# A change to a kernel

A Trainium2 kernel in Tile. Each change is traced through the code before it is run; then its result is given, and at the end why.

## The kernel

This version passes the check below. Parts that the changes do not touch are left out, as marked.

~~~python
from contextlib import ExitStack
import numpy as np
import concourse.bass as bass
import concourse.tile as tile
from concourse import mybir
from concourse.masks import make_identity
from concourse._compat import with_exitstack
F32 = mybir.dt.float32
AF = mybir.ActivationFunctionType
ALU = mybir.AluOpType
AX = mybir.AxisListType
PSUM = bass.MemoryType.PSUM
DRAM = bass.MemoryType.DRAM
B, H, W, C = 8, 56, 56, 192
NT = H * W
HC = 96
TT = 392
NTT = NT // TT
# ... lines 19 to 24 left out
HEADS, HD, WN = 6, 32, 49
C2 = 384
EXP = 768
NPAIR = H // 2
NB = NPAIR + 3
ZP = 2 * W + 1
WS = 64
OP = 2 * WS
# ... lines 33 to 38 stand in the diff
_VECS = [
# ... lines 40 to 46 stand in the diff
NV = 0
for _n, _k in _VECS:
    VOFF[_n] = NV
    NV += _k
def _reversed(ap):
    dims = [list(d) for d in ap.ap]
    step, num = dims[-1]
    return bass.AP(ap.tensor, ap.offset + (num - 1) * step, dims[:-1] + [[-step, num]])
@with_exitstack
def kernel_body(ctx: ExitStack, tc: tile.TileContext, a: dict, out: bass.AP):
    nc = tc.nc
    nimg = a["x"].shape[0]
    const = ctx.enter_context(tc.tile_pool(name="const", bufs=1))
    dram = ctx.enter_context(tc.tile_pool(name="dram", bufs=1, space=DRAM))
    def load_image(b):
        t = big.tile([HC, 2, NT], F32, tag="big", name=f"x_{b}")
# ... lines 63 to 65 left out
    def load_halves(pool, src, name):
        t = pool.tile([128, 3, NH], F32, name=name)
        for s in range(2):
            nc.sync.dma_start(
                t[64 * s:64 * s + 64], src.rearrange("(j p) n -> p j n", p=64)[:, :, s * NH:(s + 1) * NH]
            )
        return t
    def resident(name, eng=nc.sync, pool=const):
        t = pool.tile(list(a[name].shape), F32, name=name + "_sb", bufs=1)
        eng.dma_start(t, a[name])
        return t
    vecs = resident("vecs")
    gmath = resident("gmath")
    def vec(name, i=0, rows=128):
        o = VOFF[name] + i
        return vecs[0:rows, o:o + 1]
    ident = const.tile([128, 128], F32, name="ident")
    make_identity(nc, ident)
    ones = const.tile([128, 128], F32, name="ones")
# ... lines 85 to 92 stand in the diff
    nc.gpsimd.memset(eps6, 1e-6)
    lsb = const.tile([128, 3], F32, name="lsb")
    nc.vector.tensor_tensor(
        lsb, vecs[:, VOFF["b1"]:VOFF["b1"] + 3], vecs[:, VOFF["ls"]:VOFF["ls"] + 3], ALU.mult
    )
    toep = [dram.tile([NSUB, 64, W, 64], F32, name=f"toep{i}") for i in range(2)]
    qvw = [dram.tile([NSUB, W, H, 64], F32, name=f"qvw{b}") for b in range(nimg)]
    qvh = [dram.tile([NSUB, NT, 64], F32, name=f"qvh{b}") for b in range(nimg)]
    x1 = [dram.tile([C, NT], F32, name=f"x1_{b}") for b in range(nimg)]
    bmask = dram.tile([8, 128, 3 * 4 * 2 * WN], F32, name="bmask")
# ... lines 103 to 108 stand in the diff
        mv = pool.tile([HC, 2, 2], F32, name="gn_mv")
        for k in range(2):
            for t in range(NTT):
                nc.vector.bn_stats(st[:, k, t, :], x[:, k, bass.ts(t, TT)])
            nc.vector.bn_aggr(mv[:, k, :], st[:, k].rearrange("p t s -> p (t s)"))
        gm = psum.tile([HC, 2], F32, name="gn_ps", tag="gn_ps", bufs=1)
        nc.tensor.matmul(gm, gmat, mv[:, :, 0], start=True, stop=True)
        mean = pool.tile([HC, 2], F32, name="gn_mean")
        nc.vector.tensor_copy(mean, gm)
        d = pool.tile([HC, 2], F32, name="gn_d")
        nc.vector.tensor_tensor(d, mv[:, :, 0], mean, ALU.subtract)
        nc.vector.tensor_tensor(d, d, d, ALU.mult)
        nc.vector.tensor_tensor(d, d, mv[:, :, 1], ALU.add)
        gv = psum.tile([HC, 2], F32, name="gn_ps2", tag="gn_ps", bufs=1)
        nc.tensor.matmul(gv, gmat, d, start=True, stop=True)
        sc = pool.tile([HC, 2], F32, name="gn_sc")
        nc.scalar.activation(sc, gv, AF.Sqrt, bias=eps5[0:HC])
        nc.vector.reciprocal(sc, sc)
# ... lines 127 to 153 stand in the diff
        vps = psum.tile([128, 2, 512], F32, name="ln_var", tag="ln_var", bufs=1)
        for t in range(NTT):
            g, j = divmod(t, 2)
            xs = X[:, :, bass.ts(t, TT)]
            mp = psum.tile([P, TT], F32, name="ln_mean", tag="ln_b", bufs=2)
            for k in range(NC):
                nc.tensor.matmul(mp, mean_w, X[:, k, bass.ts(t, TT)], start=(k == 0), stop=(k == NC - 1))
            nc.vector.tensor_tensor(xs, xs, mp.unsqueeze(1).to_broadcast([P, NC, TT]), ALU.subtract)
            sq = pool.tile([P, NC, TT], F32, name="ln_sq", bufs=2)
            nc.scalar.activation(sq, xs, AF.Square)
            for k in range(NC):
                nc.tensor.matmul(
                    vps[32 * g:32 * g + 32, j, 0:TT], mean_w[:, 0:32], sq[:, k, :],
                    start=(k == 0), stop=(k == NC - 1),
                )
        rs = pool.tile([128, 2, TT], F32, name="ln_rs", bufs=1)
        nc.scalar.activation(rs, vps[:, :, 0:TT], AF.Sqrt, bias=eps)
        nc.vector.reciprocal(rs, rs)
        for t in range(NTT):
            g, j = divmod(t, 2)
            xs = X[:, :, bass.ts(t, TT)]
            bp = psum.tile([P, TT], F32, name="ln_rstd", tag="ln_b", bufs=2)
            nc.tensor.matmul(
# ... lines 177 to 182 stand in the diff
        nc.scalar.dma_start(pos, a["pos"])
        wsT = pool.tile([32, 2, 3, 32], F32, name="wsT", bufs=1)
        nc.scalar.dma_start(wsT, a["wsT"])
        woT = pool.tile([32, 2, D1], F32, name="woT", bufs=1)
        nc.scalar.dma_start(woT, a["woT"])
        so = VOFF["slope"]
        pw = pool.tile([128, 5, 56], F32, name="pw", bufs=1)
# ... lines 190 to 201 left out
        dec = pool.tile([128, 5, 111], F32, name="dec", bufs=1)
        nc.vector.tensor_copy(dec[:, :, 55:111], pw)
        nc.vector.tensor_copy(_reversed(dec[:, :, 0:55]), pw[:, :, 1:56])
        for i in range(2):
# ... lines 206 to 208 left out
            for l in range(3):
                nc.vector.tensor_scalar_max(h, h, 0.0)
                ps = psum.tile([128, 2, 512], F32, name="hps", tag="qv")
# ... lines 212 to 237 left out
    def build_bias_mask(psum):
        with tc.tile_pool(name="bm", bufs=2) as pool:
            rev = pool.tile([WN, WN], F32, name="rev", bufs=1)
# ... lines 241 to 256 left out
            for g in range(8):
                mk = pool.tile([128, 4, WN], F32, name="mk")
                nc.gpsimd.memset(mk, 0.0)
                for r in range(2):
                    nc.gpsimd.dma_start(mk[64 * r:64 * r + WN], mask[g, r])
                bm = pool.tile([128, 3, 4, 2, WN], F32, name="bmt")
                for h in range(HEADS):
                    nc.vector.tensor_tensor(
# ... lines 265 to 271 stand in the diff
        gn_stats_halves(x, pool, psum, sc, sh)
# ... lines 273 to 278 stand in the diff
                ns = slice(n * D1 // 2, (n + 1) * D1 // 2)
                ps = [psum.tile([2 * W, 2, 512], F32, name=f"qv{s}", tag="qv") for s in range(2)]
                for which in range(2):
                    for j in range(3):
                        for s in range(2):
                            nc.tensor.matmul(
                                ps[s][:, which, 0:D1 // 2], xn[64 * s:64 * s + 64, j, bass.ts(i, 2 * W)],
                                w_qv[64 * s:64 * s + 64, j, which, ns], start=(j == 0), stop=(j == 2),
                            )
                for s in range(2):
                    act = pool.tile([2 * W, 2, D1 // 2], F32, name="act", bufs=4)
                    nc.vector.tensor_tensor(act, ps[s][:, :, 0:D1 // 2], b_qv[:, :, ns], ALU.add)
                    nc.scalar.activation(act, act, AF.Silu)
                    nc.vector.tensor_tensor(qv[:, s, ns], act[:, 0], act[:, 1], ALU.mult)
            for s in range(2):
                h0 = H // 2 * s + 2 * i
                nc.sync.dma_start(
                    qvh[b][:, h0 * W:(h0 + 2) * W].rearrange("s t d -> t s d"),
                    qv[:, s].rearrange("t (s d) -> t s d", d=64),
                )
                for r in range(2):
                    nc.sync.dma_start(
# ... lines 301 to 308 stand in the diff
        xn = pool.tile([128, 3, NH], F32, name="xn0", bufs=1)
        for j in range(3):
            nc.vector.tensor_scalar(
                xn[:, j], x[:, j], scsh[:, b, 0, j:j + 1], scsh[:, b, 1, j:j + 1], ALU.mult, ALU.add
            )
        for g, (chunks, subs) in enumerate(PASSES):
# ... lines 315 to 318 left out
            for t, s in enumerate(subs):
# ... lines 320 to 325 left out
                for d0 in range(0, nd, 8):
# ... lines 327 to 333 left out
                    dst = o[0:rows, :, nd * t + d0:nd * t + d0 + 8]
                    src = op[0:rows].rearrange("p d h -> p h d")
# ... lines 336 to 344 left out
                    ps = psum.tile([128, 2, 512], F32, name="pj", bufs=1)
# ... lines 346 to 380 left out
    def layer1(x, b):
        with ExitStack() as st:
            pool = st.enter_context(tc.tile_pool(name=f"l1_{b}", bufs=2))
            xn = big.tile([HC, 2, NT], F32, tag="big", name=f"xn1_{b}")
            with tc.tile_pool(name=f"l1a_{b}", bufs=2, space=PSUM) as psum:
# ... lines 386 to 389 left out
            psum = st.enter_context(tc.tile_pool(name=f"l1p_{b}", bufs=2, space=PSUM))
# ... lines 391 to 399 left out
            for g in range(8):
                bm = pool.tile([128, 3, 8 * WN], F32, name="bm")
# ... lines 402 to 455 left out
                mx = pool.tile([128, 24], F32, name="mx")
# ... lines 457 to 464 left out
                for i in range(6):
                    tp = psum.tile([WN, 4, 128], F32, name="et_ps", tag="et")
# ... lines 467 to 486 left out
                for k in range(2):
                    ps = psum.tile([HC, 7, W], F32, name="pr", tag="mm")
                    pf = ps.rearrange("p h w -> p (h w)")
                    for m in range(2):
                        nc.tensor.matmul(
                            pf, w_proj[:, m, k * HC:(k + 1) * HC], oa[:, m].rearrange("p h w -> p (h w)"),
                            start=(m == 0), stop=(m == 1),
                        )
                    for dr, sr, dcol, scol in rolled(g):
                        xs = xo[:, k, sr, scol]
# ... lines 497 to 608 stand in the diff
            pool = st.enter_context(tc.tile_pool(name="cv", bufs=2))
            psum = st.enter_context(tc.tile_pool(name="cvp", bufs=3, space=PSUM))
            for g in range(C // CG):
                cs = slice(g * CG, g * CG + CG)
                wt = pool.tile([ZP, CG, BAND], F32, name="wt")
                for r in range(2):
                    nc.sync.dma_start(
                        wt[r * W:(r + 1) * W],
                        bass.AP(band.tensor, band.offset + (2 * g * CG + r) * BL, [[1, W], [2 * BL, CG], [1, BAND]]),
                    )
                nc.sync.dma_start(wt[2 * W:ZP].rearrange("p c n -> p (c n)"), row[g:g + 1])
                zc = pool.tile([ZP, nimg, CG, NB], F32, name="zc")
# ... lines 621 to 623 left out
                yc = pool.tile([OP, nimg, CG, NPAIR], F32, name="yc")
                for c4 in range(0, CG, 4):
                    ps = psum.tile([OP, 2, 512], F32, name="cps")
                    for i in range(4):
                        dst = ps[:, i // 2, 256 * (i % 2):256 * (i % 2) + nimg * NPAIR]
# ... lines 629 to 634 left out
                    for j in range(2):
                        src = ps[:, j].rearrange("p (i z) -> p i z", i=2)[:, :, 0:nimg * NPAIR]
                        src = src.rearrange("p i (b n) -> p b i n", n=NPAIR)
                        dst = yc[:, :, c4 + 2 * j:c4 + 2 * j + 2]
                        if j == 0:
                            nc.vector.tensor_copy(dst, src)
                        else:
                            nc.scalar.copy(dst, src)
                for b in range(nimg):
                    nc.sync.dma_start(yd[b][:, cs], yc[:, b])
    def layer3_out(b, pool, psum):
# ... lines 646 to 668 stand in the diff
            yt = pool.tile([OP, 4, 3, 2, 64], F32, name="yt3")
            for i in range(ni):
                for s in range(2):
                    n = PH * s + i0 + i
                    nc.vector.tensor_scalar(
                        yt[:, i, :, s], yl[:, :, n].rearrange("p (j c) -> p j c", j=3),
                        rs[:, n:n + 1], mr[:, n:n + 1], ALU.mult, ALU.add,
                    )
            for j in range(3):
                tp = psum.tile([128, 4, OP], F32, name="tp3")
# ... lines 679 to 682 left out
                src = tp[:, 0:ni].rearrange("p i (s w) -> p i s w", s=2)
                dims = [list(z) for z in src.ap]
                src = bass.AP(
# ... lines 686 to 688 left out
                dst = y[:, j, 2 * W * i0:2 * W * (i0 + ni)].rearrange("p (i s w) -> p i s w", s=2, w=W)
                nc.scalar.activation(dst, src, AF.Identity, bias=vec("be3", j), scale=vec("g3", j))
        for t in range(NTH):
            ts = bass.ts(t, TT)
            hid = pool.tile([128, 6, 2, TT], F32, name="hid")
            for m in range(6):
                ps = psum.tile([128, 2, 512], F32, name="ph")
# ... lines 696 to 702 left out
            for j in range(3):
                ps = psum.tile([128, TT], F32, name="po3")
# ... lines 705 to 712 left out
                xs = x[:, j, ts]
                nc.vector.tensor_tensor(xs, xs, z, ALU.add)
            for s in range(2):
                o0 = s * NH + t * TT
                nc.sync.dma_start(
                    out[b].rearrange("(j p) n -> p j n", p=64)[:, :, o0:o0 + TT], x[64 * s:64 * s + 64, :, ts]
                )
    scsh = const.tile([128, nimg, 2, 3], F32, name="scsh")
    with ExitStack() as st:
        pool = st.enter_context(tc.tile_pool(name="qv", bufs=2))
        psum = st.enter_context(tc.tile_pool(name="qvp", bufs=4, space=PSUM))
        w_qv = resident("w_qv", nc.scalar, pool)
# ... lines 725 to 739 stand in the diff
        pool = st.enter_context(tc.tile_pool(name="mix", bufs=2))
        psum = st.enter_context(tc.tile_pool(name="mixp", bufs=2, space=PSUM))
        w_p = resident("w_p", nc.gpsimd, pool)
        w_o = resident("w_o", nc.gpsimd, pool)
        ops = [psum.tile([128, 8, H], F32, name=f"op{k}", bufs=1) for k in range(2)]
        for op in ops:
            nc.vector.memset(op, 0.0)
        for b in range(nimg):
            layer0_mix(b, pool, psum, ops, w_p, w_o)
# ... lines 749 to 768 stand in the diff
        w1 = resident("w1", nc.gpsimd, pool)
        for b in range(nimg):
            layer3_out(b, pool, psum)
def _lay_out(inp):
    f = {k: np.asarray(v) for k, v in inp.items()}
    def cols(v, p, n):
        o = np.zeros((128, n), np.float32)
        v = np.concatenate([v, np.zeros(p * n - v.size, np.float32)])
        o[:p] = v.reshape(n, p).T
        return o
    def both(v):
        return np.tile(v.reshape(3, 64).T, (2, 1))
    l0 = lambda n: f["L0_conv_" + n]
    l1 = lambda n: f["L1_conv_" + n]
    l2 = lambda n: f["L2_conv_" + n]
    l3 = lambda n: f["L3_conv_" + n]
    v = {
        "p_b": cols(l0("p_b"), 128, 5), "slope": cols(l0("slope").reshape(-1)[DPERM], 128, 5),
        "bo1": cols(l0("t1_bo")[DPERM], 128, 5), "bo2": cols(l0("t2_bo")[DPERM], 128, 5), "o_b": both(l0("o_b")),
# ... lines 788 to 796 stand in the diff
    for i in (1, 2):
        v[f"m{i}_w0"] = cols(l0(f"t{i}_w0").reshape(-1), 32, 1)
        v[f"m{i}_b0"] = cols(l0(f"t{i}_b0"), 32, 1)
        v[f"m{i}_bs"] = cols(l0(f"t{i}_bs").reshape(-1), 32, 3)
    band = np.zeros((C, 2, BL), np.float32)
    for r in range(2):
        for n in range(8):
            i = 2 * (n // 2) + r - n % 2
            if 0 <= i < 7:
                at = BAND - 1 - WS * n
# ... lines 807 to 812 stand in the diff
    w_o = np.concatenate([l0("o_w").T, np.zeros((64, C), np.float32)])
    twice = lambda w: np.tile(w.reshape((3, 64) + w.shape[1:]).swapaxes(0, 1), (2,) + (1,) * w.ndim)
    group = np.arange(C) // 6
    gmath = np.where(group[:, None] == group, 1.0 / 12.0, 0.0).reshape(3, 64, 3, 64).transpose(1, 0, 2, 3)
    return {k: np.ascontiguousarray(z) for k, z in {
        "band": band, "band_b": band_b.reshape(C // CG, -1),
        "x": f["x"].reshape(-1, 2, NH, 3, 64).transpose(0, 1, 4, 3, 2).reshape(-1, 128, 3, NH),
        "vecs": np.concatenate([v[n] for n, _ in _VECS], axis=1),
        "gmat": np.kron(np.eye(16), np.full((6, 6), 1.0 / 6.0)).astype(np.float32),
        "pos": np.broadcast_to(np.where(lag >= 0, lag, -56 - lag), (32, 111)).astype(np.float32),
        "rev49": np.eye(WN, dtype=np.float32)[::-1],
        "gmath": np.tile(gmath, (2, 1, 1, 2)).astype(np.float32),
        "w_p": twice(l0("p_w").T), "w_qv": twice(np.stack([l0("q_w").T[:, DPERM], l0("v_w").T[:, DPERM]], axis=1)),
        "b_qv": np.concatenate([l0("q_b")[DPERM], l0("v_b")[DPERM]]),
        "w_o": blocks(w_o),
        "wsT": np.stack([l0("t1_ws"), l0("t2_ws")]).transpose(3, 0, 1, 2),
# ... lines 829 to 835 stand in the diff
    import concourse.bacc as _bacc
    from concourse.bass_utils import run_bass_kernel_spmd as _run
    nc = _bacc.Bacc("TRN2", target_bir_lowering=False, num_devices=1)
    laid = _lay_out(inputs)
    arrays, args = {}, {}
    for name, v in laid.items():
        arrays[f"in_{name}_dram"] = v
        args[name] = nc.dram_tensor(f"in_{name}_dram", v.shape, F32, kind="ExternalInput").ap()
# ... lines 844 to 849 left out
~~~

## The check

Each version is built for the chip and then run in the instruction-level simulator with its race detector on. The run must end, and the outputs must be finite and agree with the reference within bounds. A version can fail by a data race, a semaphore race, a deadlock, NaN or inf, wrong values, a read of memory that it has not written, or a refusal by the build. The simulator fills memory that was never written with NaN and refuses most reads of bytes that still belong to an earlier tile. Tile gives a tile its slot at its first write; tiles of one tag take their slots in the order in which the code first writes them, while other ready work may be reordered; a deadlock over slots is found when the kernel is built.

## Change 1, to the kernel above

~~~diff
--- before.py
+++ after.py
@@ -33,6 +33,10 @@
 BAND = 4 * OP
 BL = BAND + 56
 CG = 16
+P2 = NPAIR + 1
+R2 = P2 + 1
+CG2 = 16
+BL2 = 3 * 128
 NH = NT // 2
 NTH = NH // TT
 PH = NPAIR // 2
@@ -40,7 +44,7 @@
     ("p_b", 5), ("slope", 5), ("bo1", 5), ("bo2", 5), ("o_b", 3),
     ("m1_w0", 1), ("m1_b0", 1), ("m1_bs", 3), ("m2_w0", 1), ("m2_b0", 1), ("m2_bs", 3),
     ("g1", 2), ("be1", 2), ("bq", 2), ("bk", 2), ("bpr", 2),
-    ("b_in", 3), ("cw", 27), ("g2", 3), ("be2", 3), ("b_out", 2),
+    ("g2", 3), ("be2", 3), ("b_out", 3),
     ("g3", 3), ("be3", 3), ("b0", 6), ("b1", 3), ("ls", 3),
 ]
 VOFF = {}
@@ -85,8 +89,6 @@
     nc.gpsimd.memset(ones, 1.0)
     mean192 = const.tile([HC, HC], F32, name="mean192")
     nc.gpsimd.memset(mean192, 1.0 / C)
-    mean384 = const.tile([128, 128], F32, name="mean384")
-    nc.gpsimd.memset(mean384, 1.0 / C2)
     eps5 = const.tile([128, 1], F32, name="eps5")
     nc.gpsimd.memset(eps5, 1e-5)
     eps6 = const.tile([128, 1], F32, name="eps6")
@@ -103,6 +105,9 @@
     zd = [dram.tile([2 * W, C, NB], F32, name=f"zd{b}") for b in range(nimg)]
     yd = [dram.tile([OP, C, NPAIR], F32, name=f"yd{b}") for b in range(nimg)]
     ones_d = dram.tile([1, nimg * CG * NB], F32, name="ones_d")
+    x2 = [dram.tile([C, NT], F32, name=f"x2_{b}") for b in range(nimg)]
+    pd = [dram.tile([128, C2, P2], F32, name=f"pd{b}") for b in range(nimg)]
+    md = [dram.tile([2 * W, C2, NPAIR], F32, name=f"md{b}") for b in range(nimg)]
     xd = [dram.tile([C, NT], F32, name=f"xd{b}") for b in range(nimg)]
     def gn_stats(x, pool, psum):
         st = pool.tile([HC, 2, NTT, 6], F32, name="gn_st")
@@ -127,27 +132,35 @@
         sh = pool.tile([HC, 2], F32, name="gn_sh")
         nc.vector.scalar_tensor_tensor(sh, mean, -1.0, sc, ALU.mult, ALU.mult)
         return sc, sh
-    def gn_stats_halves(x, pool, psum, sc, sh):
-        st = pool.tile([128, 3, NTH, 6], F32, name="gh_st")
+    def gn_stats_halves(x, pool, psum, sc, sh, ptag="qv"):
+        n = x.shape[2]
+        nt = -(-n // 512)
+        st = pool.tile([128, 3, nt, 6], F32, name="gh_st")
         mv = pool.tile([128, 3, 2], F32, name="gh_mv")
         for j in range(3):
-            for t in range(NTH):
-                nc.vector.bn_stats(st[:, j, t, :], x[:, j, bass.ts(t, TT)])
+            for t in range(nt):
+                nc.vector.bn_stats(st[:, j, t, :], x[:, j, bass.ts(t, n // nt)])
             nc.vector.bn_aggr(mv[:, j, :], st[:, j].rearrange("p t s -> p (t s)"))
         def over_groups(v, name):
-            ps = psum.tile([128, 2, 512], F32, name=name, tag="qv")[:, 0, 0:3]
+            ps = psum.tile([128, 2, 512], F32, name=name, tag=ptag)[:, 0, 0:3]
             for j in range(3):
                 ks = [k for k in range(3) if abs(j - k) < 2]
                 for k in ks:
                     nc.tensor.matmul(ps[:, j:j + 1], gmath[:, k, j, :], v[:, k:k + 1], start=(k == ks[0]), stop=(k == ks[-1]))
             return ps
         mean = pool.tile([128, 3], F32, name="gh_mean")
-        nc.vector.tensor_copy(mean, over_groups(mv[:, :, 0], "gh_m"))
+        nc.vector.tensor_scalar(mean, over_groups(mv[:, :, 0], "gh_m"), n / NH, None, ALU.mult)
         d = pool.tile([128, 3], F32, name="gh_d")
         nc.vector.tensor_tensor(d, mv[:, :, 0], mean, ALU.subtract)
         nc.vector.tensor_tensor(d, d, d, ALU.mult)
         nc.vector.tensor_tensor(d, d, mv[:, :, 1], ALU.add)
-        nc.scalar.activation(sc, over_groups(d, "gh_v"), AF.Sqrt, bias=eps5)
+        if n == NH:
+            nc.scalar.activation(sc, over_groups(d, "gh_v"), AF.Sqrt, bias=eps5)
+        else:
+            z = pool.tile([128, 3], F32, name="gh_z")
+            nc.vector.scalar_tensor_tensor(z, mean, 1.0 - n / NH, mean, ALU.mult, ALU.mult)
+            nc.vector.scalar_tensor_tensor(z, over_groups(d, "gh_v"), n / NH, z, ALU.mult, ALU.add)
+            nc.scalar.activation(sc, z, AF.Sqrt, bias=eps5)
         nc.vector.reciprocal(sc, sc)
         nc.vector.scalar_tensor_tensor(sh, mean, -1.0, sc, ALU.mult, ALU.mult)
     def center_and_scale(X, P, NC, mean_w, eps, pool, psum):
@@ -177,6 +190,25 @@
                 bp, ones[32 * g:32 * g + 1, 0:P], rs[32 * g:32 * g + 1, j, :], start=True, stop=True
             )
             nc.vector.tensor_tensor(xs, xs, bp.unsqueeze(1).to_broadcast([P, NC, TT]), ALU.mult)
+    def ln_rows(yl, P, nch, eps, pool):
+        st = pool.tile([P, NPAIR, 6], F32, name="ln_st")
+        for n in range(NPAIR):
+            nc.vector.bn_stats(st[:, n], yl[:, :, n])
+        mean = pool.tile([P, NPAIR], F32, name="ln_mean")
+        nc.vector.tensor_tensor(mean, st[:, :, 1], st[:, :, 4], ALU.add)
+        d = pool.tile([P, NPAIR], F32, name="ln_d")
+        nc.vector.tensor_tensor(d, st[:, :, 1], st[:, :, 4], ALU.subtract)
+        nc.vector.tensor_tensor(d, d, d, ALU.mult)
+        var = pool.tile([P, NPAIR], F32, name="ln_var")
+        nc.vector.tensor_tensor(var, st[:, :, 2], st[:, :, 5], ALU.add)
+        nc.vector.tensor_scalar(var, var, 1.0 / nch, None, ALU.mult)
+        nc.vector.scalar_tensor_tensor(var, d, 0.25, var, ALU.mult, ALU.add)
+        rs = pool.tile([P, NPAIR], F32, name="ln_rs")
+        nc.scalar.activation(rs, var, AF.Sqrt, bias=eps[0:P])
+        nc.vector.reciprocal(rs, rs)
+        mr = pool.tile([P, NPAIR], F32, name="ln_mr")
+        nc.vector.scalar_tensor_tensor(mr, mean, -0.5, rs, ALU.mult, ALU.mult)
+        return rs, mr
     def toeplitz_rows(psum, pool):
         coef = dram.tile([2, D1, 112], F32, name="coef")
         pos = pool.tile([32, 111], F32, name="pos", bufs=1)
@@ -265,7 +297,7 @@
                         bm[:, h % 3, :, h // 3, :], mk, bt[:, h:h + 1, :].to_broadcast([128, 4, WN]), ALU.add
                     )
                 nc.gpsimd.dma_start(bmask[g], bm.rearrange("p a b c d -> p (a b c d)"))
-    def layer0_qv(b, pool, psum, w_qv, b_qv, between):
+    def layer0_in(b, pool, psum):
         x = pool.tile([128, 3, NH], F32, name="x0")
         nc.sync.dma_start(x, a["x"][b])
         sc, sh = scsh[:, b, 0], scsh[:, b, 1]
@@ -273,6 +305,8 @@
         xn = pool.tile([128, 3, NH], F32, name="xn0")
         for j in range(3):
             nc.vector.tensor_scalar(xn[:, j], x[:, j], sc[:, j:j + 1], sh[:, j:j + 1], ALU.mult, ALU.add)
+        return xn
+    def layer0_qv(b, xn, pool, psum, w_qv, b_qv, between):
         for i in range(PH):
             qv = pool.tile([2 * W, 2, D1], F32, name="qv", bufs=3)
             for n in range(2):
@@ -301,8 +335,8 @@
                         qvw[b][:, :, h0 + r].rearrange("s w d -> w s d"),
                         qv[r * W:(r + 1) * W, s].rearrange("w (s d) -> w s d", d=64),
                     )
-            if between and i % 4 == 2:
-                between.pop(0)()
+            if i in between:
+                between[i]()
     def layer0_mix(b, pool, psum, ops, w_p, w_o):
         x = pool.tile([128, 3, NH], F32, name="x0")
         nc.sync.dma_start(x, a["x"][b])
@@ -497,112 +531,173 @@
                         nc.vector.scalar_tensor_tensor(
                             xs, ps[:, dr, dcol], vec("bpr", k, HC), xs, ALU.add, ALU.add
                         )
-    def layer2(x, b):
+    def layer2_in(b, pool, psum, w_in, b_in):
+        x = pool.tile([128, 3, R2, W], F32, name="x2")
+        nc.gpsimd.memset(x[0:64, :, 0], 0.0)
+        nc.gpsimd.memset(x[64:128, :, R2 - 3:R2], 0.0)
+        src = x2[b].rearrange("(j p) (h w) -> p j h w", p=64, w=W)
+        nc.sync.dma_start(x[0:64, :, 1:R2], src[:, :, 0:R2 - 1])
+        nc.sync.dma_start(x[64:128, :, 0:R2 - 3], src[:, :, R2 - 1:H])
+        sc = pool.tile([128, 3], F32, name="sc2")
+        sh = pool.tile([128, 3], F32, name="sh2")
+        gn_stats_halves(x.rearrange("p j h w -> p j (h w)"), pool, psum, sc, sh, "pin")
+        xn = pool.tile([128, 3, R2, 64], F32, name="xn2")
+        nc.gpsimd.memset(xn[:, :, :, W:64], 0.0)
+        for j in range(3):
+            nc.vector.tensor_scalar(
+                xn[:, j, :, 0:W], x[:, j], sc[:, j:j + 1], sh[:, j:j + 1], ALU.mult, ALU.add
+            )
+        nc.gpsimd.memset(xn[0:64, :, 0, 0:W], 0.0)
+        nc.gpsimd.memset(xn[64:128, :, R2 - 3:R2, 0:W], 0.0)
+        pt = pool.tile([128, C2, P2], F32, name="pt")
+        nh = R2 // 2
+        for i in range(nh):
+            ns = 2 if i + nh < P2 else 1
+            ps = psum.tile([128, 2, 512], F32, name="pin")
+            for j in range(3):
+                for s in range(ns):
+                    nc.tensor.matmul(
+                        ps[:, s, 0:C2], xn[64 * s:64 * s + 64, j, 2 * i:2 * i + 2].rearrange("p h w -> p (h w)"),
+                        w_in[64 * s:64 * s + 64, j], start=(j == 0), stop=(j == 2),
+                    )
+            v = 0 if i == 0 else 2 if i + nh == P2 - 1 else 1
+            dims = [list(z) for z in pt.ap]
+            dst = bass.AP(pt.tensor, pt.offset + i, [dims[0], [nh, ns], [P2, C2]])
+            nc.vector.tensor_tensor(dst, ps[:, 0:ns, 0:C2], b_in[:, v, 0:ns], ALU.add)
+        nc.sync.dma_start(pd[b], pt)
+    def layer2_mix():
+        band = a["band2"]
         with ExitStack() as st:
-            pool = st.enter_context(tc.tile_pool(name=f"l2_{b}", bufs=1))
-            psum = st.enter_context(tc.tile_pool(name=f"l2p_{b}", bufs=2, space=PSUM))
-            sc, sh = gn_stats(x, pool, psum)
-            xn = big.tile([HC, 2, NT], F32, tag="big", name=f"xn2_{b}")
-            for k in range(2):
-                nc.vector.tensor_scalar(xn[:, k], x[:, k], sc[:, k:k + 1], sh[:, k:k + 1], ALU.mult, ALU.add)
-            dec = pool.tile([128, H, W], F32, name="scan_c")
-            nc.gpsimd.memset(dec, 0.6)
+            pool = st.enter_context(tc.tile_pool(name="mx", bufs=2))
+            psum = st.enter_context(tc.tile_pool(name="mxp", bufs=2, space=PSUM))
+            ema = resident("ema", nc.gpsimd, pool)
+            NG = nimg * NPAIR
+            dec = pool.tile([128, CG2 * nimg, NPAIR], F32, name="dec2", bufs=1)
+            nc.gpsimd.memset(dec, 0.36)
             nc.gpsimd.memset(dec[:, :, 0:1], 0.0)
-            dec = dec.rearrange("p h w -> p (h w)")
-            mixed = pool.tile([128, 3, NT], F32, name="mixed")
+            dec = dec.rearrange("p c n -> p (c n)")
+            for g in range(C2 // CG2):
+                cs = slice(g * CG2, (g + 1) * CG2)
+                wt = pool.tile([128, CG2, 256], F32, name="wt2")
+                nc.sync.dma_start(
+                    wt, bass.AP(band.tensor, band.offset + g * CG2 * BL2, [[1, 128], [BL2, CG2], [1, 256]])
+                )
+                zc = pool.tile([128, nimg, CG2, P2], F32, name="zc2")
+                for b in range(nimg):
+                    nc.sync.dma_start(zc[:, b], pd[b][:, cs])
+                loc = pool.tile([128, CG2, NG], F32, name="loc")
+                fwd = pool.tile([128, CG2, NG], F32, name="fwd")
+                bwd = pool.tile([128, CG2, NG], F32, name="bwd")
+                for c4 in range(0, CG2, 4):
+                    ps = psum.tile([128, 2, 512], F32, name="cv2")
+                    for i in range(4):
+                        dst = ps[:, i // 2, NG * (i % 2):NG * (i % 2 + 1)].rearrange("p (b n) -> p b n", n=NPAIR)
+                        for q in range(2):
+                            nc.tensor.matmul(
+                                dst, wt[:, c4 + i, 128 * q:128 * q + 128], zc[:, :, c4 + i, q:q + NPAIR],
+                                start=(q == 0), stop=(q == 1),
+                            )
+                    nc.scalar.copy(
+                        loc[:, c4:c4 + 4].rearrange("p (j i) z -> p j (i z)", j=2), ps[:, :, 0:2 * NG]
+                    )
+                for h in range(2):
+                    hs = slice(h * CG2 // 2, (h + 1) * CG2 // 2)
+                    f = lambda z: z[:, hs].rearrange("p c z -> p (c z)")
+                    d = dec[:, 0:CG2 // 2 * NG]
+                    nc.vector.tensor_tensor_scan(f(fwd), d, f(loc), 0.0, ALU.mult, ALU.add)
+                    nc.vector.tensor_tensor_scan(
+                        _reversed(f(bwd)), d, _reversed(f(loc)), 0.0, ALU.mult, ALU.add
+                    )
+                yc = pool.tile([2 * W, nimg, CG2, NPAIR], F32, name="yc2")
+                for c4 in range(0, CG2, 4):
+                    ps = psum.tile([2 * W, 2, 512], F32, name="mx2")
+                    for i in range(2):
+                        for k, z in enumerate((loc, fwd, bwd)):
+                            nc.tensor.matmul(
+                                ps[:, i, 0:2 * NG], ema[:, k],
+                                z[:, c4 + 2 * i:c4 + 2 * i + 2].rearrange("p c z -> p (c z)"),
+                                start=(k == 0), stop=(k == 2),
+                            )
+                    for i in range(2):
+                        src = ps[:, i, 0:2 * NG].rearrange("p (c b n) -> p b c n", c=2, n=NPAIR)
+                        dst = yc[:, :, c4 + 2 * i:c4 + 2 * i + 2]
+                        if i == 0:
+                            nc.vector.tensor_copy(dst, src)
+                        else:
+                            nc.scalar.copy(dst, src)
+                for b in range(nimg):
+                    nc.sync.dma_start(md[b][:, cs], yc[:, b])
+    def layer2_out(b, pool, psum, w_out):
+        ml = pool.tile([2 * W, C2, NPAIR], F32, name="ml")
+        nc.sync.dma_start(ml, md[b])
+        x = load_halves(pool, x2[b], "x2o")
+        rs, mr = ln_rows(ml, 2 * W, C2, eps5, pool)
+        y = pool.tile([128, 3, NT], F32, name="y2", bufs=1)
+        for n0 in range(0, NPAIR, 4):
+            yt = pool.tile([2 * W, 4, C2], F32, name="yt2")
+            for i in range(4):
+                n = n0 + i
+                if i % 2 == 0:
+                    nc.vector.tensor_scalar(yt[:, i], ml[:, :, n], rs[:, n:n + 1], mr[:, n:n + 1], ALU.mult, ALU.add)
+                else:
+                    nc.scalar.activation(yt[:, i], ml[:, :, n], AF.Identity, bias=mr[:, n:n + 1], scale=rs[:, n:n + 1])
             for m in range(3):
-                pad = pool.tile([128, H + 2, W + 2], F32, name="pad")
-                nc.gpsimd.memset(pad[:, 0:1, :], 0.0)
-                nc.gpsimd.memset(pad[:, H + 1:H + 2, :], 0.0)
-                nc.gpsimd.memset(pad[:, 1:H + 1, 0:1], 0.0)
-                nc.gpsimd.memset(pad[:, 1:H + 1, W + 1:W + 2], 0.0)
-                for t in range(NTT):
-                    ps = psum.tile([128, 7, W], F32, name="pin", tag="pj")
-                    for k in range(2):
+                tp = psum.tile([128, 4, 2 * W], F32, name="tp2")
+                for i in range(4):
+                    nc.tensor.transpose(tp[:, i], yt[:, i, 128 * m:128 * m + 128], ident[0:2 * W, 0:2 * W])
+                nc.scalar.activation(
+                    y[:, m, 2 * W * n0:2 * W * (n0 + 4)], tp.rearrange("p i n -> p (i n)"), AF.Identity,
+                    bias=vec("be2", m), scale=vec("g2", m),
+                )
+        for t in range(NTH):
+            for j in range(3):
+                ps = psum.tile([128, TT], F32, name="po2")
+                for m in range(3):
+                    for s in range(2):
                         nc.tensor.matmul(
-                            ps.rearrange("p h w -> p (h w)"), w_in[:, k, m * 128:(m + 1) * 128],
-                            xn[:, k, bass.ts(t, TT)], start=(k == 0), stop=(k == 1),
+                            ps[64 * s:64 * s + 64], w_out[:, m, 64 * j:64 * j + 64],
+                            y[:, m, s * NH + t * TT:s * NH + (t + 1) * TT], start=(m == 0), stop=(m == 2),
                         )
-                    nc.scalar.activation(
-                        pad[:, 7 * t + 1:7 * t + 8, 1:W + 1], ps, AF.Identity, bias=vec("b_in", m)
-                    )
-                loc = mixed[:, m, :]
-                loc3 = loc.rearrange("p (h w) -> p h w", w=W)
-                for tap in range(9):
-                    i, j = divmod(tap, 3)
-                    win = pad[:, i:i + H, j:j + W]
-                    wt = vec("cw", 9 * m + tap)
-                    if tap == 0:
-                        nc.vector.tensor_scalar(loc3, win, wt, None, ALU.mult)
-                    else:
-                        nc.vector.scalar_tensor_tensor(loc3, win, wt, loc3, ALU.mult, ALU.add)
-                acc = pool.tile([128, NT], F32, name="acc")
-                tmp = pool.tile([128, NT], F32, name="tmp")
-                col = pool.tile([128, NT], F32, name="col")
-                nc.scalar.copy(
-                    col.rearrange("p (w h) -> p w h", h=H), loc.rearrange("p (h w) -> p w h", w=W)
-                )
-                nc.vector.tensor_tensor_scan(acc, dec, loc, 0.0, ALU.mult, ALU.add)
-                nc.vector.tensor_tensor_scan(_reversed(tmp), dec, _reversed(loc), 0.0, ALU.mult, ALU.add)
-                nc.vector.tensor_tensor(acc, acc, tmp, ALU.add)
-                acc3 = acc.rearrange("p (h w) -> p h w", w=W)
-                for rev in range(2):
-                    d = _reversed if rev else (lambda z: z)
-                    tmp = pool.tile([128, NT], F32, name="tmp")
-                    nc.vector.tensor_tensor_scan(d(tmp), dec, d(col), 0.0, ALU.mult, ALU.add)
-                    nc.vector.tensor_tensor(acc3, acc3, tmp.rearrange("p (w h) -> p h w", h=H), ALU.add)
-                nc.vector.scalar_tensor_tensor(loc, acc, 0.25 * 0.4, loc, ALU.mult, ALU.add)
-            with tc.tile_pool(name=f"l2n_{b}", bufs=1) as lp:
-                center_and_scale(mixed, 128, 3, mean384, eps5[:, 0:1], lp, psum)
-            for t in range(NTT):
-                for m in range(3):
-                    ms = mixed[:, m, bass.ts(t, TT)]
-                    nc.scalar.activation(ms, ms, AF.Identity, bias=vec("be2", m), scale=vec("g2", m))
+                xs = x[:, j, bass.ts(t, TT)]
+                nc.vector.scalar_tensor_tensor(xs, ps, vec("b_out", j), xs, ALU.add, ALU.add)
+        for s in range(2):
+            nc.sync.dma_start(
+                xd[b].rearrange("(j p) n -> p j n", p=64)[:, :, s * NH:(s + 1) * NH], x[64 * s:64 * s + 64]
+            )
+    def layer3_in(b, pool, psum):
+        x = pool.tile([HC, 2, NT], F32, name="x3i")
+        nc.sync.dma_start(x, xd[b].rearrange("(k p) n -> p k n", p=HC))
+        sc, sh = gn_stats(x, pool, psum)
+        zp = pool.tile([HC, 2, NT + 2 * W], F32, name="zp", bufs=1)
+        nc.gpsimd.memset(zp[:, :, 0:W], 0.0)
+        nc.gpsimd.memset(zp[:, :, W + NT:], 0.0)
+        for k in range(2):
+            nc.vector.tensor_scalar(
+                zp[:, k, W:W + NT], x[:, k], sc[:, k:k + 1], sh[:, k:k + 1], ALU.mult, ALU.add
+            )
+        zt = pool.tile([2 * W, C, NB], F32, name="zt")
+        nc.gpsimd.memset(zt[:, :, 0:1], 0.0)
+        nc.gpsimd.memset(zt[:, :, NB - 1:NB], 0.0)
+        for g, b0 in enumerate(range(0, NPAIR + 1, 4)):
+            n = min(4, NPAIR + 1 - b0)
+            tp = psum.tile([2 * W, 2, 512], F32, name="zps")
+            for i in range(n):
                 for k in range(2):
-                    ps = psum.tile([HC, TT], F32, name="po2", tag="pj")
-                    for m in range(3):
-                        nc.tensor.matmul(
-                            ps, w_out[:, m, k * HC:(k + 1) * HC], mixed[:, m, bass.ts(t, TT)],
-                            start=(m == 0), stop=(m == 2),
-                        )
-                    xs = x[:, k, bass.ts(t, TT)]
-                    nc.vector.scalar_tensor_tensor(xs, ps, vec("b_out", k, HC), xs, ALU.add, ALU.add)
-    def layer3_in(x, b):
-        with ExitStack() as st:
-            pool = st.enter_context(tc.tile_pool(name=f"l3_{b}", bufs=2))
-            psum = st.enter_context(tc.tile_pool(name=f"l3p_{b}", bufs=2, space=PSUM))
-            nc.sync.dma_start(xd[b].rearrange("(k p) n -> p k n", p=HC), x)
-            sc, sh = gn_stats(x, pool, psum)
-            zp = pool.tile([HC, 2, NT + 2 * W], F32, name="zp", bufs=1)
-            nc.gpsimd.memset(zp[:, :, 0:W], 0.0)
-            nc.gpsimd.memset(zp[:, :, W + NT:], 0.0)
-            for k in range(2):
-                nc.vector.tensor_scalar(
-                    zp[:, k, W:W + NT], x[:, k], sc[:, k:k + 1], sh[:, k:k + 1], ALU.mult, ALU.add
-                )
-            zt = pool.tile([2 * W, C, NB], F32, name="zt")
-            nc.gpsimd.memset(zt[:, :, 0:1], 0.0)
-            nc.gpsimd.memset(zt[:, :, NB - 1:NB], 0.0)
-            for g, b0 in enumerate(range(0, NPAIR + 1, 4)):
-                n = min(4, NPAIR + 1 - b0)
-                tp = psum.tile([2 * W, 2, 512], F32, name="zps")
-                for i in range(n):
-                    for k in range(2):
-                        t0 = 2 * W * (b0 + i)
-                        nc.tensor.transpose(
-                            tp[:, i // 2, C * (i % 2) + HC * k:C * (i % 2) + HC * (k + 1)],
-                            zp[:, k, t0:t0 + 2 * W], ident[0:HC, 0:HC],
-                        )
-                if n == 4:
-                    src = tp[:, :, 0:2 * C].rearrange("p j (i c) -> p c j i", i=2)
-                    dst = zt[:, :, 1 + b0:5 + b0].rearrange("p c (j i) -> p c j i", i=2)
-                else:
-                    src, dst = tp[:, 0, 0:C], zt[:, :, 1 + b0]
-                if g % 2 == 0:
-                    nc.vector.tensor_copy(dst, src)
-                else:
-                    nc.scalar.copy(dst, src)
-            nc.sync.dma_start(zd[b], zt)
+                    t0 = 2 * W * (b0 + i)
+                    nc.tensor.transpose(
+                        tp[:, i // 2, C * (i % 2) + HC * k:C * (i % 2) + HC * (k + 1)],
+                        zp[:, k, t0:t0 + 2 * W], ident[0:HC, 0:HC],
+                    )
+            if n == 4:
+                src = tp[:, :, 0:2 * C].rearrange("p j (i c) -> p c j i", i=2)
+                dst = zt[:, :, 1 + b0:5 + b0].rearrange("p c (j i) -> p c j i", i=2)
+            else:
+                src, dst = tp[:, 0, 0:C], zt[:, :, 1 + b0]
+            if g % 2 == 0:
+                nc.vector.tensor_copy(dst, src)
+            else:
+                nc.scalar.copy(dst, src)
+        nc.sync.dma_start(zd[b], zt)
     def convolve():
         band, row = a["band"], a["band_b"]
         with ExitStack() as st:
@@ -646,23 +741,7 @@
         yl = pool.tile([OP, C, NPAIR], F32, name="yl")
         nc.sync.dma_start(yl, yd[b])
         x = load_halves(pool, xd[b], "x3")
-        st = pool.tile([OP, NPAIR, 6], F32, name="st3")
-        for n in range(NPAIR):
-            nc.vector.bn_stats(st[:, n], yl[:, :, n])
-        mean = pool.tile([OP, NPAIR], F32, name="mean3")
-        nc.vector.tensor_tensor(mean, st[:, :, 1], st[:, :, 4], ALU.add)
-        d = pool.tile([OP, NPAIR], F32, name="d3")
-        nc.vector.tensor_tensor(d, st[:, :, 1], st[:, :, 4], ALU.subtract)
-        nc.vector.tensor_tensor(d, d, d, ALU.mult)
-        var = pool.tile([OP, NPAIR], F32, name="var3")
-        nc.vector.tensor_tensor(var, st[:, :, 2], st[:, :, 5], ALU.add)
-        nc.vector.tensor_scalar(var, var, 1.0 / C, None, ALU.mult)
-        nc.vector.scalar_tensor_tensor(var, d, 0.25, var, ALU.mult, ALU.add)
-        rs = pool.tile([OP, NPAIR], F32, name="rs3")
-        nc.scalar.activation(rs, var, AF.Sqrt, bias=eps6[0:OP])
-        nc.vector.reciprocal(rs, rs)
-        mr = pool.tile([OP, NPAIR], F32, name="mr3")
-        nc.vector.scalar_tensor_tensor(mr, mean, -0.5, rs, ALU.mult, ALU.mult)
+        rs, mr = ln_rows(yl, OP, C, eps6, pool)
         y = pool.tile([128, 3, NH], F32, name="y3")
         for i0 in range(0, PH, 4):
             ni = min(4, PH - i0)
@@ -725,15 +804,20 @@
         b_qv = pool.tile([2 * W, 2, D1], F32, name="b_qv", bufs=1)
         nc.scalar.dma_start(b_qv.rearrange("p a d -> p (a d)"), a["b_qv"].partition_broadcast(2 * W))
         tz = st.enter_context(tc.tile_pool(name="tz", bufs=2))
-        layer0_qv(0, pool, psum, w_qv, b_qv, [])
+        xn = layer0_in(0, pool, psum)
         blocks = toeplitz_rows(psum, tz)
         build_bias_mask(psum)
         with tc.tile_pool(name="one", bufs=1) as p1:
             one = p1.tile([1, nimg * CG * NB], F32, name="one")
             nc.gpsimd.memset(one, 1.0)
             nc.gpsimd.dma_start(ones_d, one)
-        for b in range(1, nimg):
-            layer0_qv(b, pool, psum, w_qv, b_qv, blocks)
+        for b in range(nimg):
+            between = {i: blocks.pop(0) for i in (1, 7, 12) if blocks}
+            ahead = []
+            if b + 1 < nimg:
+                between[4] = lambda: ahead.append(layer0_in(b + 1, pool, psum))
+            layer0_qv(b, xn, pool, psum, w_qv, b_qv, between)
+            xn = ahead[0] if ahead else None
         for block in blocks:
             block()
     with ExitStack() as st:
@@ -749,20 +833,37 @@
     with ExitStack() as st:
         early = st.enter_context(tc.tile_pool(name="early", bufs=1))
         big = st.enter_context(tc.tile_pool(name="big", bufs=2))
-        gmat, w_qkv, w_proj, w_in, w_out = (
-            resident(n, nc.gpsimd, early) for n in ("gmat", "w_qkv", "w_proj", "w_in", "w_out")
-        )
+        gmat, w_qkv, w_proj = (resident(n, nc.gpsimd, early) for n in ("gmat", "w_qkv", "w_proj"))
         vbias = early.tile([WN, 2, C], F32, name="vbias")
         for r in range(2):
             nc.gpsimd.dma_start(vbias[:, r, :], a["b_v"].partition_broadcast(WN))
         x_next = load_image(0)
         for b in range(nimg):
             x = x_next
-            layer1(x, b)
-            layer2(x, b)
             if b + 1 < nimg:
                 x_next = load_image(b + 1)
-            layer3_in(x, b)
+            layer1(x, b)
+            nc.sync.dma_start(x2[b].rearrange("(k p) n -> p k n", p=HC), x)
+    with ExitStack() as st:
+        pool = st.enter_context(tc.tile_pool(name="l2i", bufs=2))
+        psum = st.enter_context(tc.tile_pool(name="l2ip", bufs=4, space=PSUM))
+        w_in = resident("w_in", nc.gpsimd, pool)
+        b_in = resident("b_in", nc.gpsimd, pool)
+        for b in range(nimg):
+            layer2_in(b, pool, psum, w_in, b_in)
+    layer2_mix()
+    with ExitStack() as st:
+        pool = st.enter_context(tc.tile_pool(name="l2o", bufs=2))
+        psum = st.enter_context(tc.tile_pool(name="l2op", bufs=2, space=PSUM))
+        w_out = resident("w_out", nc.gpsimd, pool)
+        for b in range(nimg):
+            layer2_out(b, pool, psum, w_out)
+    with ExitStack() as st:
+        pool = st.enter_context(tc.tile_pool(name="l3i", bufs=2))
+        psum = st.enter_context(tc.tile_pool(name="l3ip", bufs=2, space=PSUM))
+        gmat = resident("gmat", nc.gpsimd, pool)
+        for b in range(nimg):
+            layer3_in(b, pool, psum)
     convolve()
     with tc.tile_pool(name="l3o", bufs=2) as pool, tc.tile_pool(name="l3op", bufs=2, space=PSUM) as psum:
         w0 = resident("w0", nc.gpsimd, pool)
@@ -788,9 +889,7 @@
         "g1": cols(l1("gamma"), HC, 2), "be1": cols(l1("beta"), HC, 2),
         "bq": cols(l1("b_qkv")[0:C], HC, 2), "bk": cols(l1("b_qkv")[C:2 * C], HC, 2),
         "bpr": cols(l1("b_proj"), HC, 2),
-        "b_in": cols(l2("b_in"), 128, 3),
-        "cw": l2("conv_w").reshape(3, 128, 9).transpose(1, 0, 2).reshape(128, 27),
-        "g2": cols(l2("ln_g"), 128, 3), "be2": cols(l2("ln_b"), 128, 3), "b_out": cols(l2("b_out"), HC, 2),
+        "g2": cols(l2("ln_g"), 128, 3), "be2": cols(l2("ln_b"), 128, 3), "b_out": both(l2("b_out")),
         "g3": both(l3("ln_gamma")), "be3": both(l3("ln_beta")),
         "b0": cols(l3("b0"), 128, 6), "b1": both(l3("b1")), "ls": both(l3("gamma")),
     }
@@ -807,6 +906,22 @@
                 band[:, r, at - 3:at + 4] = l3("dw_kernel")[i, :, 0, :].T
     band_b = np.zeros((C, BAND), np.float32)
     band_b[:, 3 * OP:] = l3("dw_bias")[:, None]
+    band2 = np.zeros((C2, BL2), np.float32)
+    for i in range(3):
+        band2[:, 126 + 64 * i:129 + 64 * i] = l2("conv_w")[:, 0, i]
+    at = 127 - (64 * np.arange(2)[:, None] + np.arange(W))
+    eye, near = np.eye(W), 0.6 ** np.abs(np.arange(W)[:, None] - np.arange(W))
+    ema = np.zeros((128, 3, 2, W))
+    for r in range(2):
+        for s in range(2):
+            back = 0.6 ** (s - r)
+            ema[at[r], 0, s] = (1.1 * eye + 0.1 * near) if r == s else -eye / 6.0
+            ema[at[r], 1, s] = 0.1 * back * eye
+            ema[at[r], 2, s] = 0.1 / back * eye
+    b_in = np.zeros((2, 64, 3, 2, C2), np.float32)
+    b_in[:, 0:W] = l2("b_in")
+    b_in[0, :, 0, 0] = 0.0
+    b_in[1, :, 2, 1] = 0.0
     lag = 55 - np.arange(111)
     halves = lambda w: w.reshape(2, HC, -1).transpose(1, 0, 2)
     blocks = lambda w: w.reshape(-1, 128, w.shape[-1]).transpose(1, 0, 2)
@@ -829,7 +944,8 @@
         "woT": np.stack([l0("t1_wo").T[:, DPERM], l0("t2_wo").T[:, DPERM]], axis=1),
         "w_qkv": halves(l1("w_qkv")), "w_proj": halves(l1("w_proj")), "b_v": l1("b_qkv")[2 * C:],
         "rel": l1("rel_table")[::-1].T, "mask": l1("mask_matrix"),
-        "w_in": halves(l2("W_in")), "w_out": blocks(l2("W_out")),
+        "w_in": twice(l2("W_in")), "b_in": b_in.reshape(128, 3, 2, C2), "band2": band2,
+        "ema": ema.reshape(128, 3, 2 * W).astype(np.float32), "w_out": blocks(l2("W_out")),
         "w0": twice(l3("w0")), "w1": blocks(l3("w1")),
     }.items()}
 def kernel(**inputs):
~~~

### Trace

1. The hunks in order.
 - Constants: P2=29, R2=30, CG2=16, BL2=384.
 - `_VECS`: `b_in` and `cw` go, `b_out` becomes 3 columns. `mean384` goes.
 - DRAM: adds `x2`, `pd`, `md`.
 - `gn_stats_halves`: length from `x.shape[2]`, tag argument, correction for padded rows.
 - `ln_rows`: new helper, taken out of `layer3_out`.
 - `layer0_in`/`layer0_qv`: split, with `between` now a dict.
 - `layer2`: becomes `layer2_in`, `layer2_mix`, `layer2_out`. `layer3_in` gets its pools from outside and reads `xd`.
 - Driver: `load_image(b + 1)` moves ahead of `layer1`, with tag "big" in a pool of `bufs=2`. New phases follow.
 - `_lay_out`: `band2`, `ema`, `b_in` and new shapes.

2. `gn_stats_halves`. In layer 0, n=1568, nt=4, width 392 and factor 1.0, as before. In layer 2, n=30*56=1680, nt=4, width 420, under 512. Real positions number 3136 and padded ones 3360, so the ratio is 1680/1568 = n/NH. The padded average of (x-m)^2 times r equals var + (r-1)m^2, and `1.0 - n / NH` times mean squared removes the excess. The algebra is right. Each VectorE instruction has only one PSUM input.

3. Layer 0 prefetch. Does the lambda see a wrong `b`? It is called at i=4 of the same iteration, before the loop advances. Tag `xn0` has two slots: image b+1 takes the second while b is read, and b+2 is written only during b+1, when b's readers precede it. `blocks.pop(0)` runs only under `if blocks`; leftovers run at the end. This closes.

4. `layer2_in` coverage. Partitions 0-63: row 0 is set, rows 1..29 are loaded from source rows 0..28. Partitions 64-127: rows 0..26 come from 29..55 and rows 27..29 are set. `xn` gets columns 56..63 zeroed and pad rows zeroed after the affine. `pt`: i=0 writes pairs 0 and 15, i=13 writes 13 and 28, i=14 writes 14 alone (ns=1). All 29 are written. `v` is 0 at i=0 (padded row 0, no bias) and 2 at i=13 (pair 28, second row has no bias), agreeing with `b_in[0, :, 0, 0]` and `b_in[1, :, 2, 1]`. The row tiles s=0 and s=1 write `ps[:, s]`, separate banks. Tag "pin" takes 4*2 = 8 banks, and the statistics share it.

5. `layer2_in` space per partition: x2 40320, xn2 46080, pt 89088, w_in 4608, b_in 9216, about 189.3 thousand bytes, plus some 7 thousand of constants and small tiles. The usable space is about 208 KiB.

6. `layer2_mix`. `wt[p, c, n]` is band2[c, p+n], with maximum index 127+255=382 < 384. Output column 127-(64s+w) with input position 64(s+i)+w+j-1 gives index 126+64i+j, exactly where `band2[:, 126 + 64 * i:129 + 64 * i]` puts the taps. Vertical EMA: pairs decay by 0.36; for r=1, s=0 the forward sum is (fwd-loc)/0.6, hence the -1/6 term; the backward case mirrors it. The horizontal part is loc + 0.1(near + eye) = 1.1 eye + 0.1 near. With eight images NG=224, 2*NG=448 fits a bank. PSUM: cv2 4 + mx2 4 = 8 banks. SBUF: about 192.8 thousand bytes plus constants. No fault here.

7. `layer2_out`. tp2 is 4*112*4=1792 bytes, one bank. Interleaved groups on `ps[64 * s:64 * s + 64]` share a bank but occupy different quadrants; the Trainium skill's PSUM page states that a starting matmul clears bits only in the quadrants it writes. The residual and `b_out` use the (64s+p, j) layout with `both`. `md` to `ml` shapes agree, [112, 384, 28].

8. The layer 1 loop. Pool: `big = st.enter_context(tc.tile_pool(name="big", bufs=2))`. `load_image` makes `big.tile([HC, 2, NT], F32, tag="big", name=f"x_{b}")`. `layer1` makes `xn = big.tile([HC, 2, NT], F32, tag="big", name=f"xn1_{b}")`. Are three tiles live at once? Before the change the order was x_0, xn1_0, xn2_0, x_1: x_0 held one slot and the others took the second in turn.

9. After the change, trip b=0: x_0 takes the first slot by `load_image(0)`, x_1 the second by `load_image(b + 1)` ahead of `layer1(x, b)`, then xn1_0 needs a third. Its slot must come from x_0 or x_1.
 - x_0: it is last read by `nc.sync.dma_start(x2[b].rearrange(...), x)` after `layer1`. `layer1` hands back nothing, so its result reaches that DMA only through x, updated by the residual adds on `xs`, which depend on the attention computed from xn1_0. The release of x_0 therefore follows xn1_0.
 - x_1: its accessors are `layer1(x_1, 1)` and the store in trip 1. That call writes xn1_1, which has the same tag and comes after xn1_0 in first-write order.
 Both releases sit behind the tile that wants the slot.

10. Could something loosen this? Lines 63-65 of `load_image` are left out, but the function's result is consumed as the image, so it must be filled there. Slots are given at first write in code order, so x_1 cannot be postponed behind xn1_0. Removing `layer2` from the loop took away xn2, not xn1, and the diff leaves `bufs=2`. The cycle stands.

11. `layer3_in` and the rest: `gmat` is loaded again before use, `xd` is written for each image earlier, and PSUM is zps 4 + gn_ps 1 banks. Nothing else found. The shape of `conv_w` is not printed.

12. Weighing: the arithmetic of the new layer 2 holds on the printed lines. The one fault is that x_0, x_1 and xn1_0 need three slots of a two-slot tag in the first trip, on every schedule with more than one image. The forecast is a deadlock over slots, expected to be found while the kernel is built.

Verdict before the run: it deadlocks (chance of passing: 4 in 100).

### Result

The version deadlocked.

~~~text
DeadlockException: Deadlock detected!
Tile xn1_0_17667 (needed by I-17706, InstTensorScalarPtr from kernel.py::422) is waiting for a slot of tag 'big' of pool 'big' (bufs=2); all of that tag's slots are held by x_0_17658, x_1_17661.
Tile bm_18226 (needed by I-18227, InstDMACopy from kernel.py::436) is waiting for a slot of tag 'bm' (without tag= or offset=, a tile's tag is its name) of pool 'l1_0' (bufs=2); all of that tag's slots are held by bm_17806, bm_18016.
If the tiles on a line above must be live at the same time, raise bufs= for their tag or give some of them another tag.
  line 961, in kernel: with tile.TileContext(nc) as tc:
~~~

## Trying a fix

Step 9 found this fault: xn1_0_17667 needs a slot of tag "big", whose two (bufs=2) stay with x_0_17658 and x_1_17661. Loading the next image after `layer1(x, b)` lets it reuse xn1_0's slot, with no third slot to fit in space.

~~~diff
--- before.py
+++ after.py
@@ -841,7 +841,7 @@
         for b in range(nimg):
             x = x_next
+            layer1(x, b)
             if b + 1 < nimg:
                 x_next = load_image(b + 1)
-            layer1(x, b)
             nc.sync.dma_start(x2[b].rearrange("(k p) n -> p k n", p=HC), x)
     with ExitStack() as st:
~~~

The order of first writes becomes x_0, xn1_0, x_1, xn1_1. x_1 waits only for the readers of xn1_0, and xn1_1 waits for the store of x_0, so neither wait points forward. The wait on `bm` behind xn1_0 should go with it. No space is added. The load can still precede the store of x. The remaining risk is a fault in the new layer 2 phases that the deadlock hid, such as the shape of `conv_w`, which is not printed. Chance of passing: 88 in 100.

The patched version passed the check.

The run confirms that the deadlock is gone and that the new layer 2 phases pass as written; the patched version was not run on a chip. The patch cures the fault. It gives up the early load: the next image now waits until the readers of `xn1` are done, so it no longer overlaps all of `layer1`. Another place to mend is `bufs=2` of `big`, or a tag of its own for `xn1`; their space rests on left-out lines of `layer1`.

## Why change 1 failed

The rule, stated in the section on the check, is that a slot goes out at a tile's first write, in code order within a tag. A tile that wants a slot can therefore never be served by one whose last use must wait, through a dependence or through the order of first writes in the tag, until that tile has been written. A last use that merely stands later in the code does not block it, since other ready work may be reordered. Before the change the load came after `layer2`, so `x_0`, `xn1_0`, `xn2_0`, `x_1` never needed three live tiles. That order was the protection; `layer1` itself is not altered.

On a chip. The build stops while the instructions are being ordered, so no program exists and nothing reaches a chip.

The trace in hindsight. The forecast before the first run was right. Steps 8 to 10 decided it, and they hold.

Recounted: the `layer2_in` tiles sum to 189312 bytes, the `layer2_mix` tiles to 192832, and tag "pin" takes 8 banks.

Step 9 rests partly on left-out lines, since the definition of `xo`, behind `xs`, is not printed; the message confirms that `x_0` is held. Step 10 likewise assumed the body of `load_image`, and the message shows `x_1` holding a slot. The pass of the patched version settles, as far as the check goes, the doubts about new layer 2 arithmetic, space and the unprinted `conv_w` shape.

To carry over. When a prefetch is moved ahead of the work on the current item, count the tiles of its tag that are live together, including scratch tiles that the work takes under the same tag, and compare with `bufs`.
